# A change to a kernel

A Trainium2 kernel in raw Bass. Each change is traced through the code before it is run; then its result is given, and at the end why.

## The inputs

From the reference program:

~~~python
kernel_name = 'mk_cond_resid_d4_seqx_r4_0424c8'
~~~

The reference program's inputs, by name, type and shape:

~~~text
x: float32 [8, 512, 256]
itok_B_0_2: int32 [8]
itok_B_0_30: int32 [8]
itok_B_0_7: int32 [8]
condB_zX: float32 [8]
condB_zY: float32 [8]
condB_zR: float32 [8]
L0_cond_W1: float32 [256, 64]
L0_cond_b1: float32 [64]
L0_cond_v: float32 [64]
L1_cond_W: float32 [32, 256, 256]
L1_cond_b: float32 [32, 256]
L2_cond_wi: float32 [1024, 256]
L2_cond_wo: float32 [256, 1024]
L2_cond_common_wi_a: float32 [16, 256]
L2_cond_common_wi_b: float32 [1024, 16]
L2_cond_common_wo_a: float32 [16, 1024]
L2_cond_common_wo_b: float32 [256, 16]
L2_cond_experts_wi_a: float32 [8, 16, 256]
L2_cond_experts_wi_b: float32 [8, 1024, 16]
L2_cond_experts_wo_a: float32 [8, 16, 1024]
L2_cond_experts_wo_b: float32 [8, 256, 16]
~~~

## The kernel

This version passes the check below. Parts that the changes do not touch are left out, as marked.

~~~python
from contextlib import ExitStack
import concourse.bass as bass
from concourse import mybir
F32 = mybir.dt.float32
F32R = mybir.dt.float32r
BF16 = mybir.dt.bfloat16
I32 = mybir.dt.int32
ALU = mybir.AluOpType
ACT = mybir.ActivationFunctionType
ds = bass.ds
P = 128
B, S, D = 8, 512, 256
A = 64
F = 1024
C = D // P
J = S // P
KF = F // P
LORA_ALPHA = 2.0
RC = 16
ND = D + 2
NCAT, NEXP = 31, 8
XR = 4
Q = 32
NEG = -1e30
CF_ID, CF_TOK = 0, P
CF_LO, CF_SIGN = CF_TOK + J, CF_TOK + J + 2 + 1
CF_CLO, CF_CSIGN, CF_PICK = CF_SIGN + 3, CF_SIGN + 3 + B, CF_SIGN + 3 + 2 * B
CF_N = CF_PICK + J
CB_ID, CB_LO, CB_UP = 0, P, 2 * P
CB_MASK = 3 * P
CB_HOT = CB_MASK + 3 * J
CB_CSEL = CB_HOT + B
CB_N = CB_CSEL + P
GROUPS = [range(0, 2), range(2, B)]
EX = P + 1
WS = 4
EARLY = 6
ALPHA_N = D + F
BETA_N = F + D
def need(eng, sem, value):
    if isinstance(value, int) and value <= 0:
        return
    eng.wait_ge(sem, value)
def build(nc, xT_d, xn_d, cf_d, cb_d, typeq_d, types_d, ids_d, z_d, w1_d, b1v_d, wc_d, bc_d, wi_d, wo_d,
          la_common_d, la_expert_d, lb_common_d, lb_expert_d, out_d):
    with ExitStack() as ctx:
        def sb(name, shape, dt=F32):
            return ctx.enter_context(nc.sbuf_tensor(name, shape, dt))
        def bank(name):
            return ctx.enter_context(nc.psum_tensor(name, [P, S], F32))
        def sem(name):
            return ctx.enter_context(nc.semaphore(name))
        cf = sb("cf", [P, CF_N])
        cb = sb("cb", [P, CB_N], BF16)
# ... lines 55 to 59 left out
        rowc = sb("rowc", [P, 4])
# ... lines 61 to 73 left out
        diagterm = sb("diagterm", [P, 2, B, P], BF16)
        m3 = [sb(f"m3{g}", [P, S + J], BF16) for g in range(2)]
        scol = [sb(f"scol{g}", [P, J, 3 * Q]) for g in range(2)]
        e_in = sb("e_in", [P, 2, B, J])
        e_all = sb("e_all", [P, 2, B, J])
        zeros = sb("zeros", [P, S], BF16)
        lowest = sb("lowest", [P, 1])
        blockmax = sb("blockmax", [P, 2, J])
        maxcol = sb("maxcol", [P, 2, 1])
        maxtmp = sb("maxtmp", [P, J])
        coef = [sb(f"coef{g}", [P, S], F32R) for g in range(2)]
        e4_hi = sb("e4_hi", [P, J * EX], F32R)
        e4_lo = sb("e4_lo", [P, J * EX], F32R)
# ... lines 87 to 118 left out
        hid_lo = sb("hid_lo", [P, 2, S], F32R)
        x3 = sb("x3", [P, C, S])
        x3_next = sb("x3_next", [P, C, S])
        xT = scratch[:, :].rearrange("p (r c s) -> p r c s", r=XR, c=C)
        t_lin, t_quad, t_y, t_out = (xT[:, i] for i in range(4))
        rowbuf = [x2[:, :, :, :].rearrange("p a c s -> p (a c) s"), scratch[:, 0:4 * S].rearrange("p (a s) -> p a s", a=4)]
        negmax = sb("negmax", [3 * Q, S + J])
        rest = sb("rest", [3 * Q, S + J])
        mid = sb("mid", [3 * Q, S + J], BF16)
        xb = [bank("xb0"), bank("xb1")]
        tb_ = ctx.enter_context(nc.psum_tensor("tb", [P, C, S], F32))
        ob = ctx.enter_context(nc.psum_tensor("ob", [P, C, S], F32))
        rb = [bank("rb0"), bank("rb1")]
        names = """ld_cf ld_cb ld_types ld_z ld_w1 ld_wi ld_wo ld_common ld_xn ld_wc ld_lora ld_ids
        proj_mm score_mm turned tanh_done scol_done sel_done m3_done srow_used
        spread_mm e_in_done e_done coef_raw_done coef_hi_done coef_done
        carry_mm logit_mm num_mm turn_mm l1_mm fold_mm hid_mm out_mm
        h_hi_done exp_done c_hi_done x1_hi_done x2_done x2_hi_done hid_hi_done w_hi_done lin_done wc_hi_done
        h_lo_done e4_hi_done e4_lo_done c_done p_hi_done p_lo_done x1_done x1_lo_done x2_lo_done hid_lo_done w_sum_done
        x3_done quad_done out_done dve_step den_step prod_done
        zeros_done warm_zero end_out end_x3 end_lin end_y end_stored e4_zero ones_done lora_hi_done lora_done wc_res_done wc_lo_done w_lo_done srow_step pick_started mid_done mid_placed row_types y_done near_done shifted diag_step diag_done types_done stored""".split()
        s = {n: sem(n) for n in names}
        end_shifted = [sem(f"end_shifted{c}") for c in range(C)]
        ld_xT = [sem(f"ld_xT{i}") for i in range(XR)]
        block = ctx.enter_context(nc.Block())
        FOLDS = [("wi", 0, 0), ("wi", 1, 0), ("wo", 0), ("wo", 1), ("wi", 0, 1), ("wi", 1, 1), ("wo", 2), ("wo", 3)]
        NFOLD = len(FOLDS)
        fold_at = {f: i for i, f in enumerate(FOLDS)}
        LORA = [(slice(0, D), slice(0, F)), (slice(D, D + F), slice(F, F + D))]
        def group(n):
            return 0 if isinstance(n, int) and n in GROUPS[0] else 1
        def score_bank(g):
            return ob[:, 1, :] if g else tb_[:, 0, :]
        def spread(e4):
            return e4[:, :].rearrange("p (j x) -> p j x", x=EX)[:, :, 0:P:J]
        def wfold(f, part):
            if f[0] == "wi":
                return {"raw": wi, "hi": wi_hi, "lo": wi_lo}[part][:, f[1], f[2] * S:(f[2] + 1) * S]
            return {"raw": wo, "hi": wo_hi, "lo": wo_lo}[part][:, 2 * f[1]:2 * f[1] + 2, :].rearrange("p k d -> p (k d)")
        def near_features(eng, b):
            eng.wait_ge(s["shifted"], 4 * 16 * (b + 1))
            for c in range(C):
                eng.tensor_tensor(x3_next[:, c, :], x3_next[:, c, :], x3[:, 1 - c, :], ALU.add).then_inc(s["near_done"], 1)
        def product(eng, b):
            eng.wait_ge(s["lin_done"], b + 1)
            eng.tensor_tensor(t_lin, t_lin, x3[:, :, :], ALU.mult).then_inc(s["prod_done"], 1)
        @block.sync
        def _(sp):
            def load_xT(b):
                if b >= XR:
                    sp.wait_ge(s["proj_mm"], b - XR + 1)
                sp.dma_start(xT[:, b % XR], xT_d[b]).then_inc(ld_xT[b % XR], 16)
            def load_xn(n, slot):
                if not (isinstance(n, int) and n < 2):
                    sp.wait_ge(s["h_hi_done"], n)
                    sp.wait_ge(s["x1_done"], J * (n - 1))
                sp.dma_start(xn[:, ds(slot, 1)], xn_d[ds(n, 1)].rearrange("b p j d -> p b j d")).then_inc(s["ld_xn"], 16)
            def load_wc(n, slot):
                cat = sp.value_load(ids[0:1, ds(n, 1)], min_val=0, max_val=NCAT)
                need(sp, s["x2_done"], C * (n - 1))
                need(sp, s["wc_lo_done"], n)
                sp.dma_start(wc_raw[:, :, :], wc_d[ds(cat, 1)].rearrange("e p c d -> (e p) c d")).then_inc(s["ld_wc"], 16)
                sp.dma_start(bc[:, ds(slot, 1)], bc_d[ds(cat, 1)].rearrange("e p c -> p e c")).then_inc(s["ld_wc"], 16)
            def load_lora(n):
                expert = sp.value_load(ids[0:1, ds(n + B, 1)], min_val=0, max_val=NEXP - 1)
                need(sp, s["lora_done"], 4 * n)
                for raw, expert_d in ((la_raw, la_expert_d), (lb_raw, lb_expert_d)):
                    sp.dma_start(raw[4 * RC:, :], expert_d[ds(expert, 1)].rearrange("e r n -> (e r) n")).then_inc(s["ld_lora"], 16)
# ... lines 187 to 212 left out
            def shifts(half):
                return (((slice(1, P), slice(0, P - 1)), (slice(0, 1), slice(0, 1))) if half == 0 else
                        ((slice(0, P - 1), slice(1, P)), (slice(P - 1, P), slice(P - 1, P))))
            def shift(b):
                sp.wait_ge(s["x3_done"], b + 1)
                for half in range(C):
                    for to, at in shifts(half):
                        sp.dma_start(x3_next[to, half, :], x3[at, 1 - half, :]).then_inc(s["shifted"], 16)
            def store(n):
                sp.wait_ge(s["out_done"], n + 1)
                sp.dma_start(out_d[ds(n, 1)].rearrange("b p c s -> (b p) c s"), t_out).then_inc(s["stored"], 16)
            def step(b, l3=True, xn_left=True):
                slot = b & 1
                load_lora(b + 1)
                if l3:
                    shift(b - 1)
                load_wc(b + 1, 1 - slot)
                if xn_left:
                    load_xn(b + 2, slot)
                if l3:
                    store(b - 1)
# ... lines 234 to 249 left out
        def _(pe):
            def split_matmul(out, w_hi, w_lo, x_hi, x_lo, first, last):
                pe.matmul(out, w_hi, x_hi, start=first, stop=False)
                pe.matmul(out, w_hi, x_lo, start=False, stop=False)
                return pe.matmul(out, w_lo, x_hi, start=False, stop=last)
            def project(b):
                pe.wait_ge(ld_xT[b % XR], 16 * (b // XR + 1))
                if b >= 2:
                    pe.wait_ge(s["scol_done"], b - 1)
                for c in range(C):
                    mm = pe.matmul(rb[b % 2][0:A, :], w1[:, c, :], xT[:, b % XR, c, :], start=c == 0, stop=c == C - 1)
                mm.then_inc(s["proj_mm"], 1)
            def score(b):
                pe.wait_ge(s["tanh_done"], b + 1)
                for j in range(J):
                    mm = pe.matmul(rb[b % 2][:, j:j + 1], tanhT[:, b % 2, j * P:(j + 1) * P], b1v[:, 1:2],
                                   start=True, stop=True)
                mm.then_inc(s["score_mm"], 1)
            def score_rows(g):
                pe.wait_ge(s["scol_done"], GROUPS[g].stop)
                for j in range(J):
                    mm = pe.transpose(score_bank(g)[0:3 * Q, j * P:(j + 1) * P], scol[g][:, j, :], cf[:, CF_ID:CF_ID + P])
                mm.then_inc(s["turned"], 1)
            def spread_maxima(g):
                pe.wait_ge(s["m3_done"], g + 1)
                pe.wait_ge(s["mid_placed"], g + 1)
                if g:
                    pe.wait_ge(s["x2_done"], C * 2)
                else:
                    pe.wait_ge(s["sel_done"], 1)
                blocks = m3[g][:, S:S + J]
                for b in GROUPS[g]:
                    pe.matmul(xb[1][:, b * J:(b + 1) * J], sel[:, b, :], blocks, start=True, stop=True)
                pe.matmul(xb[1][:, B * J:(B + 1) * J], cb[:, CB_CSEL:CB_CSEL + P], blocks, start=True, stop=True)
                pe.matmul(xb[0][:, :], cb[:, CB_CSEL:CB_CSEL + P], m3[g][:, 0:S], start=True, stop=True)\
                    .then_inc(s["spread_mm"], 1)
            def carry_sums(n):
                need(pe, s["x2_done"], C * n)
                if isinstance(n, int) and n == 0:
                    pe.wait_ge(s["ones_done"], 2)
                if isinstance(n, int) and n in (0, 2):
                    pe.wait_ge(s["coef_raw_done"], group(n) + 1)
                pe.wait_ge(s["e4_lo_done"], n + 1)
                pe.wait_ge(s["h_hi_done"], n + 1)
                pe.wait_ge(s["h_lo_done"], n + 1)
                for j in range(J):
                    cols = slice(j * P, (j + 1) * P)
                    mm = split_matmul(xb[0][:, 0:ND], e4_hi[:, cols], e4_lo[:, cols], h_hi[:, j, :], h_lo[:, j, :],
                                      j == 0, j == J - 1)
                mm.then_inc(s["carry_mm"], 1)
            def logits(n):
                need(pe, s["x2_done"], C * n)
                if isinstance(n, int) and n in (0, 2):
                    pe.wait_ge(s["e_in_done"], group(n) + 1)
                if isinstance(n, int) and n == 0:
                    pe.wait_ge(s["diag_done"], 1)
                pe.matmul(xb[1][:, :], sel[:, ds(n, 1), :].rearrange("p o m -> p (o m)"), m3[group(n)][:, 0:S],
                          start=True, stop=False)
                pe.matmul(xb[1][:, :], cb[:, CB_ID:CB_ID + P], diagmask[:, ds(n, 1), :].broadcast_to([P, J, P]),
                          start=False, stop=True).then_inc(s["logit_mm"], 1)
            def pool_block(n, j):
                if j == 0:
# ... lines 312 to 323 left out
            def turn(n, j):
                pe.wait_ge(s["x1_done"], J * n + j + 1)
                if j == 0:
                    pe.wait_ge(s["w_sum_done"], 2 if isinstance(n, int) and n == 0 else NFOLD * n + NFOLD // 2)
                for c in range(C):
                    mm = pe.transpose(tb_[:, c, j * P:(j + 1) * P], x1n[:, j, c * P:(c + 1) * P], cf[:, CF_ID:CF_ID + P])
                mm.then_inc(s["turn_mm"], 1)
            def layer1(n):
                pe.wait_ge(s["x1_hi_done"], n + 1)
                pe.wait_ge(s["x1_lo_done"], n + 1)
                pe.wait_ge(s["wc_hi_done"], n + 1)
                pe.wait_ge(s["wc_lo_done"], n + 1)
                for co in range(C):
                    for c in range(C):
                        cols = slice(co * P, (co + 1) * P)
                        mm = split_matmul(xb[co][:, :], wc_hi[:, c, cols], wc_lo[:, c, cols], x1_hi[:, c, :], x1_lo[:, c, :],
                                          c == 0, c == C - 1)
                    mm.then_inc(s["l1_mm"], 1)
            def fold(n, f):
                i = fold_at[f]
                if i in (0, 2):
                    pe.wait_ge(s["lora_done"], 4 * n + i + 2)
                first = isinstance(n, int) and n == 0
                if i in ((2, 3) if first else (NFOLD // 2, NFOLD // 2 + 1)):
                    pe.wait_ge(s["x1_lo_done"], n + 1)
                elif first and i < 2:
                    pe.wait_ge(s["srow_used"], 1)
                else:
                    pe.wait_ge(s["w_sum_done"], NFOLD * n + i - 1)
                if f[0] == "wi":
                    mm = pe.matmul(tb_[:, i % 2, :], la[:, f[1] * P:(f[1] + 1) * P], lb[:, f[2] * S:(f[2] + 1) * S],
                                   start=True, stop=True)
                else:
                    for k in range(2):
                        kf = 2 * f[1] + k
                        mm = pe.matmul(tb_[:, i % 2, k * D:(k + 1) * D], la[:, D + kf * P:D + (kf + 1) * P], lb[:, F:F + D],
                                       start=True, stop=True)
                mm.then_inc(s["fold_mm"], 1)
# ... lines 362 to 377 left out
            def output(b, k):
# ... lines 379 to 388 left out
                for c in range(C):
# ... lines 390 to 392 left out
                    if c == 0 and k == KF - 1 and isinstance(b, int) and b == B - 1:
                        mm.then_inc(s["end_out"], 1)
                mm.then_inc(s["out_mm"], 1)
            def keep_warm(count):
                for _ in range(count):
                    pe.matmul(ob[:, 0, :], zeros[:, 0:P], zeros[:, :], start=True, stop=True)
            pe.wait_ge(s["warm_zero"], 1)
            keep_warm(8)
            pe.wait_ge(s["ld_w1"], 32)
# ... lines 402 to 405 left out
            pe.wait_ge(s["ld_cf"], 16)
            score_rows(0)
            project(2)
            project(3)
            score(2)
            score(3)
            project(4)
            keep_warm(4)
            spread_maxima(0)
            project(5)
            carry_sums(0)
            logits(0)
            score(4)
            fold(0, FOLDS[0])
            fold(0, FOLDS[1])
            pool_block(0, 0)
            pool_block(0, 1)
            score(5)
            pool_block(0, 2)
# ... lines 425 to 494 left out
        def _(act):
            def split_h(n):
                act.wait_ge(s["ld_xn"], 16 * (n + 1))
                need(act, s["num_mm"], J * n)
                act.activation(h_hi[:, :, 0:D], xn[:, ds(n & 1, 1)].rearrange("p o j d -> p (o j) d"),
                               ACT.Copy).then_inc(s["h_hi_done"], 1)
            def exps(n):
                act.wait_ge(s["logit_mm"], n + 1)
                need(act, s["p_lo_done"], n)
                for l in range(J):
                    act.activation(p_raw[:, 0, l * P:(l + 1) * P], xb[1][:, l * P:(l + 1) * P], ACT.Exp,
                                   bias=scol[group(n)][:, l, ds(n, 1)]).then_inc(s["exp_done"], 1)
            def round_carry(n):
                act.wait_ge(s["carry_mm"], n + 1)
                need(act, s["num_mm"], J * n)
                act.activation(cs[:, :], xb[0][:, 0:ND], ACT.Copy,
                               scale=cf[:, ds(n + CF_CSIGN, 1)]).then_inc(s["c_hi_done"], 1)
            def spread_exps(g):
                act.wait_ge(s["e_in_done"], g + 1)
                bs = GROUPS[g]
                act.activation(e_all[:, g, bs.start:bs.stop], e_in[:, g, bs.start:bs.stop], ACT.Exp).then_inc(s["e_done"], 1)
                act.activation(p_raw[:, 1, :], xb[0][:, :], ACT.Exp, bias=maxcol[:, g]).then_inc(s["coef_raw_done"], 1)
            def round_coef(g):
                act.wait_ge(s["coef_raw_done"], g + 1)
                act.activation(coef[g][:, :], p_raw[:, 1, :], ACT.Copy,
                               scale=cf[:, CF_SIGN + 2:CF_SIGN + 3]).then_inc(s["coef_hi_done"], 1)
            def start_pick(g):
                act.wait_ge(s["row_types"], 1)
                act.wait_ge(s["srow_step"], 2 * g + 1)
                if g:
                    act.wait_ge(s["m3_done"], g)
                act.activation(negmax[:, 0:S], rowbuf[g][0:3 * Q, 0, :], ACT.Copy,
                               scale=rowc[0:3 * Q, 0:1]).then_inc(s["pick_started"], 1)
            def place_mid(g):
                act.wait_ge(s["mid_done"], g + 1)
                act.activation(m3[g][Q:2 * Q, :], mid[Q:2 * Q, :], ACT.Copy).then_inc(s["mid_placed"], 1)
            def split_x1(n):
                act.wait_ge(s["turn_mm"], J * (n + 1))
                need(act, s["l1_mm"], C * n)
                act.activation(x1_hi[:, :, :], tb_[:, :, :], ACT.Copy).then_inc(s["x1_hi_done"], 1)
            def bias_x2(n):
                need(act, s["x3_done"], n - 1)
                for c in range(C):
                    act.wait_ge(s["l1_mm"], C * n + c + 1)
                    act.activation(x2[:, ds(n & 1, 1), c, :].rearrange("p o s -> p (o s)"), xb[c][:, :], ACT.Identity,
                                   bias=bc[:, ds(n & 1, 1), c]).then_inc(s["x2_done"], 1)
            def split_wc(n):
                act.wait_ge(s["wc_res_done"], 2 * (n + 1))
                need(act, s["l1_mm"], C * n)
                act.activation(wc_hi[:, :, :], wc_raw[:, :, :], ACT.Copy).then_inc(s["wc_hi_done"], 1)
            def round_lora(n, g):
                if g == 0:
                    act.wait_ge(s["ld_lora"], 2 * 16 * (n + 1))
                need(act, s["fold_mm"], NFOLD * n - 2 + 2 * g)
                for i, cols in enumerate(LORA[g]):
                    part, raw = ((la, la_raw), (lb, lb_raw))[i]
                    act.activation(part[:, cols], raw[:, cols], ACT.Copy,
                                   scale=cf[:, CF_SIGN + i:CF_SIGN + i + 1]).then_inc(s["lora_hi_done"], 1)
            def relu_hidden(b, k):
                act.wait_ge(s["hid_mm"], KF * b + k + 1)
                need(act, s["out_mm"], KF * b + k - 1)
                act.activation(hid_hi[:, k % 2, :], rb[k % 2][:, :], ACT.Relu).then_inc(s["hid_hi_done"], 1)
            def split_w(n, i):
                act.wait_ge(s["w_sum_done"], NFOLD * n + i + 1)
                used = KF * n - (KF // 2 if i < NFOLD // 2 else 0)
                need(act, s["hid_mm"] if FOLDS[i][0] == "wi" else s["out_mm"], used)
                act.activation(wfold(FOLDS[i], "hi"), w_sum[:, i % WS, :], ACT.Copy).then_inc(s["w_hi_done"], 1)
            def linear(b):
                act.wait_ge(s["x3_done"], b + 1)
                need(act, s["quad_done"], b)
                if isinstance(b, int) and b == 0:
                    act.wait_ge(s["m3_done"], 2)
                act.activation(t_lin, x3[:, :, :], ACT.Identity, bias=zc[:, 1, ds(b, 1)],
                               scale=zc[:, 2, ds(b, 1)]).then_inc(s["lin_done"], 1)
            def tanh(b):
                act.wait_ge(s["proj_mm"], b + 1)
                if b >= 2:
                    act.wait_ge(s["score_mm"], b - 1)
                act.activation(tanhT[:, b % 2, :], rb[b % 2][0:A, :], ACT.Tanh, bias=b1v[:, 0:1]).then_inc(s["tanh_done"], 1)
            act.wait_ge(s["ld_w1"], 32)
            tanh(0)
            tanh(1)
            split_h(0)
            act.wait_ge(s["ld_cf"], 16)
            start_pick(0)
            tanh(2)
            tanh(3)
            act.wait_ge(s["ld_common"], 2 * 16)
            round_lora(0, 0)
            tanh(4)
            place_mid(0)
            spread_exps(0)
            round_coef(0)
            tanh(5)
            round_carry(0)
            exps(0)
            split_wc(0)
            round_lora(0, 1)
            split_w(0, 0)
            split_w(0, 1)
            tanh(6)
            split_x1(0)
            tanh(7)
            split_h(1)
            split_w(0, 2)
            bias_x2(0)
            split_w(0, 3)
            def step(b, last=False, h_left=True):
                n = b + 1
                first = isinstance(b, int) and b == 0
# ... lines 605 to 660 left out
        def _(v):
            steps = [0]
            def link(ins):
                ins.then_inc(s["dve_step"], 1)
                steps[0] += 1
                v.wait_ge(s["dve_step"], steps[0])
            def scores_in(b):
                g = group(b)
                v.wait_ge(s["score_mm"], b + 1)
                src = rb[b % 2][:, 0:J].rearrange("p (j o) -> p j o", o=1).broadcast_to([P, J, 3])
                v.tensor_copy(scol[g][:, :, b:b + 2 * Q + 1:Q], src).then_inc(s["scol_done"], 1)
            def types_masks():
# ... lines 673 to 677 left out
                link(v.tensor_scalar(batc[:, 2], batc[:, 3], -1.0, 1.0, ALU.mult, ALU.add))
                v.tensor_scalar(batneg[:, :, :], batc[:, 0:3], NEG, None, ALU.mult).then_inc(s["types_done"], 1)
                link(v.tensor_copy(typeq[:, :], typeq_i[:, :]))
                for col in range(2):
# ... lines 682 to 684 left out
                link(v.tensor_scalar(rowneg[:, :], rowc[:, 0:3], NEG, None, ALU.mult))
                v.tensor_scalar(rowc[:, 0:3], rowc[:, 0:3], -1.0, None, ALU.mult).then_inc(s["row_types"], 1)
                v.wait_ge(s["row_types"], 1)
                v.wait_ge(s["ld_cb"], 16)
                link(v.tensor_scalar(blockneg[:, :], cb[:, CB_MASK:CB_MASK + J], rowneg[:, 0:1], None, ALU.mult))
                for t in (1, 2):
                    link(v.scalar_tensor_tensor(out=blockneg[:, :], in0=cb[:, CB_MASK + t * J:CB_MASK + (t + 1) * J],
                                                scalar=rowneg[:, t:t + 1], in1=blockneg[:, :], op0=ALU.mult, op1=ALU.add))
                q3 = slice(3 * Q, 4 * Q)
                for g in range(2):
                    link(v.tensor_copy(m3[g][q3, 0:S].rearrange("p (j t) -> p j t", j=J),
                                       blockneg[q3, :].rearrange("p (j o) -> p j o", o=1).broadcast_to([Q, J, P])))
                    link(v.memset(m3[g][q3, S:S + J], 0.0))
            def counts():
                v.wait_ge(s["ld_cf"], 16)
                link(v.tensor_tensor(cnt_a[:, :], batc[:, 0], batc[:, 1], ALU.subtract))
                link(v.tensor_scalar(cnt_b[:, :], batc[:, 1], float(S + 1), None, ALU.mult))
                link(v.scalar_tensor_tensor(out=cnt_b[:, :], in0=batc[:, 2], scalar=float(S - 1), in1=cnt_b[:, :],
                                            op0=ALU.mult, op1=ALU.add))
                for j in range(J):
                    link(v.scalar_tensor_tensor(out=cnt[:, :, j], in0=cnt_a[:, :], scalar=cf[:, CF_TOK + j:CF_TOK + j + 1],
                                                in1=cnt_b[:, :], op0=ALU.mult, op1=ALU.add))
            def reaction():
                v.wait_ge(s["ld_z"], 16)
                link(v.tensor_tensor(zc[:, 0], z[:, 0], z[:, 1], ALU.add))
                link(v.tensor_scalar(zc[:, 1], zc[:, 0], -2.0, 1.0, ALU.mult, ALU.add))
                link(v.tensor_tensor(zc[:, 1], zc[:, 1], z[:, 2], ALU.add))
                link(v.tensor_scalar(zc[:, 2], z[:, 2], -1.0, None, ALU.mult))
            rows = slice(0, 3 * Q)
            def row_maxima(g):
                premax, postmax = (rowbuf[g][rows, i, :] for i in range(2))
                srow = score_bank(g)[rows, :]
                floor = lowest[rows, :].broadcast_to([3 * Q, S])
                v.wait_ge(s["turned"], g + 1)
                v.tensor_tensor_scan(premax, srow, floor, -3e38, ALU.max, ALU.max).then_inc(s["srow_step"], 1)
                v.tensor_tensor_scan(postmax[:, ::-1], srow[:, ::-1], floor, -3e38, ALU.max, ALU.max)\
                    .then_inc(s["srow_step"], 1)
                v.tensor_reduce(blockmax[rows, g, :], srow.rearrange("p (j t) -> p j t", j=J), mybir.AxisListType.X,
                                ALU.max).then_inc(s["srow_used"], 1)
                v.wait_ge(s["srow_used"], g + 1)
                link(v.tensor_scalar(negmax[:, S:S + J], blockmax[rows, g, :], -1.0, None, ALU.mult))
            def others_maxima(g):
                premax, postmax, exmax = (rowbuf[g][rows, i, :] for i in range(3))
                v.wait_ge(s["srow_step"], 2 * (g + 1))
                link(v.tensor_tensor(exmax[:, 1:S - 1], premax[:, 0:S - 2], postmax[:, 2:S], ALU.max))
                link(v.tensor_copy(exmax[:, 0:1], postmax[:, 1:2]))
                link(v.tensor_copy(exmax[:, S - 1:S], premax[:, S - 2:S - 1]))
            def pick_maxima(g):
                premax, postmax, exmax = (rowbuf[g][rows, i, :] for i in range(3))
                out = negmax[:, 0:S]
                v.wait_ge(s["pick_started"], g + 1)
                link(v.scalar_tensor_tensor(out=out, in0=postmax, scalar=rowc[rows, 1:2], in1=out, op0=ALU.mult, op1=ALU.add))
                link(v.scalar_tensor_tensor(out=out, in0=exmax, scalar=rowc[rows, 2:3], in1=out, op0=ALU.mult, op1=ALU.add))
            def part_maxima(g):
                link(v.tensor_copy(m3[g][rows, :], negmax[:, :]))
                link(v.tensor_tensor(rest[:, :], negmax[:, :], m3[g][rows, :], ALU.subtract))
                v.tensor_copy(mid[:, :], rest[:, :]).then_inc(s["mid_done"], 1)
                v.wait_ge(s["mid_done"], g + 1)
                link(v.tensor_tensor(rest[:, :], rest[:, :], mid[:, :], ALU.subtract))
                v.tensor_copy(m3[g][2 * Q:3 * Q, :], rest[2 * Q:3 * Q, :]).then_inc(s["m3_done"], 1)
            def spread_in(g):
                bs = GROUPS[g]
                v.wait_ge(s["spread_mm"], g + 1)
                link(v.tensor_tensor(maxtmp[:, :], xb[1][:, B * J:(B + 1) * J], cf[:, CF_PICK:CF_PICK + J], ALU.mult))
                link(v.tensor_reduce(maxcol[:, g], maxtmp[:, :], mybir.AxisListType.X, ALU.add))
                v.tensor_tensor(e_in[:, g, bs.start:bs.stop], xb[1][:, bs.start * J:bs.stop * J].rearrange("p (b j) -> p b j", j=J),
                                scol[g][:, :, bs.start:bs.stop].rearrange("p j b -> p b j"), ALU.add).then_inc(s["e_in_done"], 1)
            def split_coef(g):
                v.wait_ge(s["coef_hi_done"], g + 1)
                v.scalar_tensor_tensor(out=coef[g][:, :], in0=p_raw[:, 1, :], scalar=cf[:, CF_LO + 2:CF_LO + 3],
                                       in1=coef[g][:, :].bitcast(F32), op0=ALU.mult, op1=ALU.add).then_inc(s["coef_done"], 1)
            def spread_e(n):
                if isinstance(n, int) and n in (0, 2):
                    v.wait_ge(s["e_done"], group(n) + 1)
                    v.wait_ge(s["e4_zero"], 2)
                need(v, s["carry_mm"], n)
                e = e_all[:, group(n), ds(n, 1), :].rearrange("p o j -> p (o j)").rearrange("p (j o) -> p j o", o=1)\
                    .broadcast_to([P, J, Q])
                v.tensor_scalar(spread(e4_hi), e, 1.0, None, ALU.mult).then_inc(s["e4_hi_done"], 1)
                v.wait_ge(s["e4_hi_done"], n + 1)
                v.tensor_tensor(spread(e4_lo), e, spread(e4_hi).bitcast(F32), ALU.subtract).then_inc(s["e4_lo_done"], 1)
            def split_carry(n):
                v.wait_ge(s["c_hi_done"], n + 1)
                v.scalar_tensor_tensor(out=cs[:, :], in0=xb[0][:, 0:ND], scalar=cf[:, ds(n + CF_CLO, 1)],
                                       in1=cs[:, :].bitcast(F32), op0=ALU.mult, op1=ALU.add).then_inc(s["c_done"], 1)
            def split_p(n):
                v.wait_ge(s["exp_done"], J * (n + 1))
                need(v, s["num_mm"], J * n)
                v.tensor_copy(p_hi[:, :], p_raw[:, 0, :]).then_inc(s["p_hi_done"], 1)
                v.wait_ge(s["p_hi_done"], n + 1)
                v.tensor_tensor(p_lo[:, :], p_raw[:, 0, :], p_hi[:, :].bitcast(F32), ALU.subtract).then_inc(s["p_lo_done"], 1)
            def finish_x1(n, j):
                v.wait_ge(s["num_mm"], J * n + j + 1)
                v.tensor_tensor(den[:, 0, j:j + 1], xb[j % 2][:, D:D + 1], cnt[:, ds(n, 1), j], ALU.mult).then_inc(s["den_step"], 1)
                v.wait_ge(s["den_step"], 2 * (J * n + j) + 1)
                v.reciprocal(den[:, 1, j:j + 1], den[:, 0, j:j + 1]).then_inc(s["den_step"], 1)
                v.wait_ge(s["den_step"], 2 * (J * n + j) + 2)
                need(v, s["turn_mm"], J * (n - 1) + j + 1)
                v.scalar_tensor_tensor(out=x1n[:, j, :], in0=xb[j % 2][:, 0:D], scalar=den[:, 1, j:j + 1],
                                       in1=xn[:, ds(n & 1, 1), j, :].rearrange("p o d -> p (o d)"), op0=ALU.mult,
                                       op1=ALU.add).then_inc(s["x1_done"], 1)
            def split_lora(n, g):
                for i, cols in enumerate(LORA[g]):
                    part, raw = ((la, la_raw), (lb, lb_raw))[i]
                    v.wait_ge(s["lora_hi_done"], 4 * n + 2 * g + i + 1)
                    v.scalar_tensor_tensor(out=part[:, cols], in0=raw[:, cols], scalar=cf[:, CF_LO + i:CF_LO + i + 1],
                                           in1=part[:, cols].bitcast(F32), op0=ALU.mult, op1=ALU.add).then_inc(s["lora_done"], 1)
            def split_x1(n):
                v.wait_ge(s["x1_hi_done"], n + 1)
                need(v, s["l1_mm"], C * n)
                v.tensor_tensor(x1_lo[:, :, :], tb_[:, :, :], x1_hi[:, :, :].bitcast(F32), ALU.subtract).then_inc(s["x1_lo_done"], 1)
            def split_x2(n, chunks=range(C)):
                need(v, s["hid_mm"], KF * n)
                for c in chunks:
                    x2_c = x2[:, ds(n & 1, 1), c, :].rearrange("p o s -> p (o s)")
                    v.wait_ge(s["x2_done"], C * n + c + 1)
                    v.tensor_scalar(x2_hi[:, c, :], x2_c, 1.0, None, ALU.mult).then_inc(s["x2_hi_done"], 1)
                    v.wait_ge(s["x2_hi_done"], C * n + c + 1)
                    v.tensor_tensor(x2_lo[:, c, :], x2_c, x2_hi[:, c, :].bitcast(F32), ALU.subtract).then_inc(s["x2_lo_done"], 1)
            def add_w(n, i):
                v.wait_ge(s["fold_mm"], NFOLD * n + i + 1)
                need(v, s["w_hi_done"], NFOLD * n + i - WS + 1)
                need(v, s["w_lo_done"], NFOLD * n + i - WS + 1)
                v.scalar_tensor_tensor(out=w_sum[:, i % WS, :], in0=tb_[:, i % 2, :], scalar=LORA_ALPHA,
                                       in1=wfold(FOLDS[i], "raw"), op0=ALU.mult, op1=ALU.add).then_inc(s["w_sum_done"], 1)
            def split_hidden(b, k):
                v.wait_ge(s["hid_hi_done"], KF * b + k + 1)
                need(v, s["out_mm"], KF * b + k - 1)
                v.scalar_tensor_tensor(out=hid_lo[:, k % 2, :], in0=rb[k % 2][:, :], scalar=0.0, in1=hid_hi[:, k % 2, :].bitcast(F32),
                                       op0=ALU.max, op1=ALU.subtract).then_inc(s["hid_lo_done"], 1)
            def finish_x3(b):
                v.wait_ge(s["out_mm"], KF * (b + 1))
                need(v, s["lin_done"], b)
                need(v, s["y_done"], 3 * b)
                need(v, s["prod_done"], b)
                need(v, s["near_done"], C * b)
                need(v, s["quad_done"], b)
                v.tensor_tensor(x3[:, :, :], ob[:, :, :], x2[:, ds(b & 1, 1)].rearrange("p o c s -> p (o c) s"),
                                ALU.add).then_inc(s["x3_done"], 1)
            def quadratic(b):
                v.wait_ge(s["prod_done"], b + 1)
                v.wait_ge(s["near_done"], C * (b + 1))
                need(v, s["out_done"], b)
                v.scalar_tensor_tensor(out=t_quad, in0=x3_next[:, :, :], scalar=z[:, 0, ds(b, 1)], in1=t_lin, op0=ALU.mult,
                                       op1=ALU.add).then_inc(s["quad_done"], 1)
            def finish_out(b):
                v.wait_ge(s["y_done"], 3 * (b + 1))
                v.wait_ge(s["quad_done"], b + 1)
                need(v, s["stored"], 16 * b)
                v.scalar_tensor_tensor(out=t_out, in0=t_y, scalar=z[:, 1, ds(b, 1)], in1=t_quad, op0=ALU.mult,
                                       op1=ALU.add).then_inc(s["out_done"], 1)
            def finish_last():
# ... lines 837 to 844 left out
                    v.tensor_tensor(x3[:, c, :], ob[:, c, :], x2[:, b % 2, c, :], ALU.add).then_inc(s["end_x3"], 1)
                v.wait_ge(s["out_done"], b)
                v.wait_ge(s["end_x3"], C)
                for c in range(C):
                    v.wait_ge(s["end_lin"], c + 1)
                    link(v.tensor_tensor(t_lin[:, c, :], t_lin[:, c, :], x3[:, c, :], ALU.mult))
                    link(v.scalar_tensor_tensor(out=t_quad[:, c, :], in0=x3[:, 1 - c, :], scalar=z_x, in1=t_lin[:, c, :],
                                                op0=ALU.mult, op1=ALU.add))
                v.wait_ge(s["stored"], 16 * b)
                for c in (1, 0):
                    v.wait_ge(s["end_y"], 3 * (c + 1))
                    link(v.scalar_tensor_tensor(out=t_quad[:, c, :], in0=t_y[:, c, :], scalar=z_y, in1=t_quad[:, c, :],
                                                op0=ALU.mult, op1=ALU.add))
                    v.wait_ge(end_shifted[c], 2 * 16)
                    v.scalar_tensor_tensor(out=t_out[:, c, :], in0=x3_next[:, c, :], scalar=z_x, in1=t_quad[:, c, :],
                                           op0=ALU.mult, op1=ALU.add).then_inc(s["out_done"], 1)
            v.memset(zeros[:, :], 0.0).then_inc(s["warm_zero"], 1)
            v.memset(scol[0][:, :, :], 0.0).then_inc(s["zeros_done"], 1)
            v.memset(scol[1][:, :, :], 0.0).then_inc(s["zeros_done"], 1)
            v.memset(lowest[:, :], -3e38).then_inc(s["zeros_done"], 1)
            types_masks()
            counts()
            v.wait_ge(s["zeros_done"], 3)
            scores_in(0)
            scores_in(1)
            row_maxima(0)
            others_maxima(0)
            pick_maxima(0)
            scores_in(2)
            scores_in(3)
            part_maxima(0)
            spread_in(0)
            spread_e(0)
            split_lora(0, 0)
            split_coef(0)
            split_carry(0)
            scores_in(4)
            split_p(0)
            v.wait_ge(s["ld_wi"], 16)
            add_w(0, 0)
            finish_x1(0, 0)
            finish_x1(0, 1)
            scores_in(5)
# ... lines 888 to 902 left out
            def step(b, last=False, e_left=True):
# ... lines 904 to 944 left out
                    pick_maxima(1)
                else:
                    quadratic(b - 1)
                split_hidden(b, 6)
                split_x1(n)
                if first:
                    part_maxima(1)
                split_hidden(b, 7)
                if not first:
                    finish_out(b - 1)
                split_x2(n)
                add_w(n, 4)
                add_w(n, 5)
# ... lines 958 to 970 left out
        def _(pool):
            def add_residual(n):
                pool.wait_ge(s["ld_wc"], 32 * (n + 1))
                for c in range(C):
                    diag = wc_raw[:, c, c * P:(c + 1) * P]
                    pool.tensor_tensor(diag, diag, cf[:, CF_ID:CF_ID + P], ALU.add).then_inc(s["wc_res_done"], 1)
            def split_wc(n):
                pool.wait_ge(s["wc_hi_done"], n + 1)
                need(pool, s["l1_mm"], C * n)
                pool.tensor_tensor(wc_lo[:, :, :], wc_raw[:, :, :], wc_hi[:, :, :].bitcast(F32), ALU.subtract).then_inc(s["wc_lo_done"], 1)
            def split_w(n, i):
                pool.wait_ge(s["w_hi_done"], NFOLD * n + i + 1)
                pool.tensor_tensor(wfold(FOLDS[i], "lo"), w_sum[:, i % WS, :], wfold(FOLDS[i], "hi").bitcast(F32),
                                   ALU.subtract).then_inc(s["w_lo_done"], 1)
            def along_tokens(b):
                pool.wait_ge(s["x3_done"], b + 1)
                need(pool, s["out_done"], b)
                ends = ((0, 1), (S - 1, S - 2))
                for t, at in ends:
                    pool.tensor_tensor(t_y[:, :, t:t + 1], x3[:, :, at:at + 1], x3[:, :, at:at + 1],
                                       ALU.add).then_inc(s["y_done"], 1)
                pool.tensor_tensor(t_y[:, :, 1:S - 1], x3[:, :, 0:S - 2], x3[:, :, 2:S], ALU.add).then_inc(s["y_done"], 1)
            def split_h(n):
                pool.wait_ge(s["h_hi_done"], n + 1)
                need(pool, s["num_mm"], J * n)
                pool.tensor_tensor(h_lo[:, :, 0:D], xn[:, ds(n & 1, 1)].rearrange("p o j d -> p (o j) d"),
                                   h_hi[:, :, 0:D].bitcast(F32), ALU.subtract).then_inc(s["h_lo_done"], 1)
            def diagonal_masks():
                pool.wait_ge(s["types_done"], 1)
                terms = (diagmask[:, :, :], diagterm[:, 0], diagterm[:, 1])
                for t, col in enumerate((CB_LO, CB_UP, CB_ID)):
                    pool.tensor_tensor(terms[t], cb[:, col:col + P].rearrange("p (o m) -> p o m", o=1).broadcast_to([P, B, P]),
                                       batneg[:, t].rearrange("p (b o) -> p b o", o=1).broadcast_to([P, B, P]),
                                       ALU.mult).then_inc(s["diag_step"], 1)
                pool.wait_ge(s["diag_step"], 3)
                pool.tensor_tensor(diagmask[:, :, :], diagmask[:, :, :], terms[1], ALU.add).then_inc(s["diag_step"], 1)
                pool.wait_ge(s["diag_step"], 4)
                pool.tensor_tensor(diagmask[:, :, :], diagmask[:, :, :], terms[2], ALU.add).then_inc(s["diag_done"], 1)
            pool.memset(h_lo[:, :, D:ND].bitcast(F32), 0.0).then_inc(s["ones_done"], 1)
            pool.memset(h_hi[:, :, D:ND].bitcast(F32), 1.0).then_inc(s["ones_done"], 1)
            pool.memset(e4_hi[:, :].bitcast(F32), 0.0).then_inc(s["e4_zero"], 1)
            pool.memset(e4_lo[:, :].bitcast(F32), 0.0).then_inc(s["e4_zero"], 1)
            pool.wait_ge(s["ld_cb"], 16)
            pool.tensor_copy(sel[:, :, :], cb[:, CB_HOT:CB_HOT + B].rearrange("p (k o) -> p k o", o=1)
                             .broadcast_to([P, B, P])).then_inc(s["sel_done"], 1)
            diagonal_masks()
            split_h(0)
            pool.wait_ge(s["ld_cf"], 16)
            add_residual(0)
            split_wc(0)
            split_w(0, 0)
            split_w(0, 1)
            split_h(1)
            for i in range(2, EARLY):
                split_w(0, i)
            def step(b, last=False, h_left=True):
                n = b + 1
                for i in range(EARLY, NFOLD):
# ... lines 1029 to 1058 left out
                    pool.tensor_tensor(t_y[:, c, to], x3[:, c, before], x3[:, c, behind], ALU.add).then_inc(s["end_y"], 1)
def kernel(**inputs):
# ... lines 1061 to 1066 left out
    def halves(x, axis):
        x = np.moveaxis(x, axis, -1)
        x = np.moveaxis(x.reshape(x.shape[:-1] + (P, C)), -1, -2)
        return np.moveaxis(x, (-2, -1), (axis, axis + 1))
# ... lines 1071 to 1078 left out
    cb = np.zeros((P, CB_N), np.float32)
# ... lines 1080 to 1124 left out
    for name in ("la_common", "lb_common"):
        arrays[name] = np.tile(arrays[name], (4, 1))
    for name in ("la_expert", "lb_expert"):
        arrays[name] = np.tile(arrays[name], (1, 4, 1))
    nc = bacc.Bacc("TRN2", target_bir_lowering=False, num_devices=1)
    feed, args = {}, []
    for name, array in arrays.items():
        array = np.ascontiguousarray(array)
        feed[f"{name}_dram"] = array
        args.append(nc.dram_tensor(f"{name}_dram", array.shape, mybir.dt.from_np(array.dtype), kind="ExternalInput").ap())
    out = nc.dram_tensor("out_dram", (B, P, C, S), F32, kind="ExternalOutput").ap()
# ... lines 1136 to 1139 left out
~~~

## The check

Each version is built for the chip and then run in the instruction-level simulator with its race detector on. The run must end, and the outputs must be finite and agree with the reference within bounds. A version can fail by a data race, a semaphore race, a deadlock, NaN or inf, wrong values, a read of memory that it has not written, or a refusal by the build. The simulator fills memory that was never written with NaN and refuses most reads of bytes that still belong to an earlier tile. The race detector takes semaphore waits and drains, with what follows from them, as order. Queue order serves between TensorE's matmuls and transposes, except in the row-tile case below; on another engine it does not order a compute instruction's write after an earlier compute instruction's read, whatever the distance. It also counts as data races, when nothing orders them, two engines on one PSUM bank and 32-partition quadrant, reads included; two matmuls from different row tiles of one tiling mode into one bank and quadrant; and two Pool instructions in which different Q7 cores both read or both write the same 16 partitions, the cores being counted from each operand's start partition. A wait on an engine's compute instruction covers its earlier compute instructions. Most reads of SBUF or PSUM bytes last written under another tensor's name are refused, padding included.

## Change 1, to the kernel above

~~~diff
--- before.py
+++ after.py
@@ -77,6 +77,8 @@
         e_in = sb("e_in", [P, 2, B, J])
         e_all = sb("e_all", [P, 2, B, J])
         zeros = sb("zeros", [P, S], BF16)
+        tanh_warm = sb("tanh_warm", [P, 1])
+        sel_f = sb("sel_f", [P, 3, P])
         lowest = sb("lowest", [P, 1])
         blockmax = sb("blockmax", [P, 2, J])
         maxcol = sb("maxcol", [P, 2, 1])
@@ -122,7 +124,7 @@
         xT = scratch[:, :].rearrange("p (r c s) -> p r c s", r=XR, c=C)
         t_lin, t_quad, t_y, t_out = (xT[:, i] for i in range(4))
         rowbuf = [x2[:, :, :, :].rearrange("p a c s -> p (a c) s"), scratch[:, 0:4 * S].rearrange("p (a s) -> p a s", a=4)]
-        negmax = sb("negmax", [3 * Q, S + J])
+        negmax = sb("negmax", [P, S + J])
         rest = sb("rest", [3 * Q, S + J])
         mid = sb("mid", [3 * Q, S + J], BF16)
         xb = [bank("xb0"), bank("xb1")]
@@ -136,7 +138,7 @@
         h_hi_done exp_done c_hi_done x1_hi_done x2_done x2_hi_done hid_hi_done w_hi_done lin_done wc_hi_done
         h_lo_done e4_hi_done e4_lo_done c_done p_hi_done p_lo_done x1_done x1_lo_done x2_lo_done hid_lo_done w_sum_done
         x3_done quad_done out_done dve_step den_step prod_done
-        zeros_done warm_zero end_out end_x3 end_lin end_y end_stored e4_zero ones_done lora_hi_done lora_done wc_res_done wc_lo_done w_lo_done srow_step pick_started mid_done mid_placed row_types y_done near_done shifted diag_step diag_done types_done stored""".split()
+        zeros_done warm_zero end_out end_x3 end_lin end_y end_stored e4_zero ones_done lora_hi_done lora_done wc_res_done wc_lo_done w_lo_done srow_step pick_started mid_done mid_placed negmax_done sel_f_done row_types y_done near_done shifted diag_step diag_done types_done stored""".split()
         s = {n: sem(n) for n in names}
         end_shifted = [sem(f"end_shifted{c}") for c in range(C)]
         ld_xT = [sem(f"ld_xT{i}") for i in range(XR)]
@@ -271,12 +273,18 @@
                     mm = pe.transpose(score_bank(g)[0:3 * Q, j * P:(j + 1) * P], scol[g][:, j, :], cf[:, CF_ID:CF_ID + P])
                 mm.then_inc(s["turned"], 1)
             def spread_maxima(g):
+                if g == 0:
+                    pe.wait_ge(s["negmax_done"], 1)
+                    pe.wait_ge(s["sel_f_done"], 4)
+                    blocks = negmax[:, S:S + J]
+                    for b in GROUPS[0]:
+                        pe.matmul(xb[1][:, b * J:(b + 1) * J], sel_f[:, b, :], blocks, start=True, stop=True)
+                    pe.matmul(xb[1][:, B * J:(B + 1) * J], sel_f[:, 2, :], blocks, start=True, stop=True)
+                    pe.matmul(xb[0][:, :], sel_f[:, 2, :], negmax[:, 0:S], start=True, stop=True).then_inc(s["spread_mm"], 1)
+                    return
                 pe.wait_ge(s["m3_done"], g + 1)
                 pe.wait_ge(s["mid_placed"], g + 1)
-                if g:
-                    pe.wait_ge(s["x2_done"], C * 2)
-                else:
-                    pe.wait_ge(s["sel_done"], 1)
+                pe.wait_ge(s["x2_done"], C * 2)
                 blocks = m3[g][:, S:S + J]
                 for b in GROUPS[g]:
                     pe.matmul(xb[1][:, b * J:(b + 1) * J], sel[:, b, :], blocks, start=True, stop=True)
@@ -409,12 +417,11 @@
             project(3)
             score(2)
             score(3)
+            spread_maxima(0)
             project(4)
-            keep_warm(4)
-            spread_maxima(0)
-            project(5)
             carry_sums(0)
             logits(0)
+            project(5)
             score(4)
             fold(0, FOLDS[0])
             fold(0, FOLDS[1])
@@ -523,7 +530,7 @@
                 act.wait_ge(s["srow_step"], 2 * g + 1)
                 if g:
                     act.wait_ge(s["m3_done"], g)
-                act.activation(negmax[:, 0:S], rowbuf[g][0:3 * Q, 0, :], ACT.Copy,
+                act.activation(negmax[0:3 * Q, 0:S], rowbuf[g][0:3 * Q, 0, :], ACT.Copy,
                                scale=rowc[0:3 * Q, 0:1]).then_inc(s["pick_started"], 1)
             def place_mid(g):
                 act.wait_ge(s["mid_done"], g + 1)
@@ -571,6 +578,8 @@
                 if b >= 2:
                     act.wait_ge(s["score_mm"], b - 1)
                 act.activation(tanhT[:, b % 2, :], rb[b % 2][0:A, :], ACT.Tanh, bias=b1v[:, 0:1]).then_inc(s["tanh_done"], 1)
+            act.wait_ge(s["warm_zero"], 1)
+            act.activation(tanh_warm[:, :], zeros[:, 0:1], ACT.Tanh)
             act.wait_ge(s["ld_w1"], 32)
             tanh(0)
             tanh(1)
@@ -581,14 +590,14 @@
             tanh(3)
             act.wait_ge(s["ld_common"], 2 * 16)
             round_lora(0, 0)
+            spread_exps(0)
             tanh(4)
             place_mid(0)
-            spread_exps(0)
             round_coef(0)
-            tanh(5)
             round_carry(0)
             exps(0)
             split_wc(0)
+            tanh(5)
             round_lora(0, 1)
             split_w(0, 0)
             split_w(0, 1)
@@ -691,10 +700,10 @@
                     link(v.scalar_tensor_tensor(out=blockneg[:, :], in0=cb[:, CB_MASK + t * J:CB_MASK + (t + 1) * J],
                                                 scalar=rowneg[:, t:t + 1], in1=blockneg[:, :], op0=ALU.mult, op1=ALU.add))
                 q3 = slice(3 * Q, 4 * Q)
-                for g in range(2):
-                    link(v.tensor_copy(m3[g][q3, 0:S].rearrange("p (j t) -> p j t", j=J),
+                for tile in (m3[0], m3[1], negmax):
+                    link(v.tensor_copy(tile[q3, 0:S].rearrange("p (j t) -> p j t", j=J),
                                        blockneg[q3, :].rearrange("p (j o) -> p j o", o=1).broadcast_to([Q, J, P])))
-                    link(v.memset(m3[g][q3, S:S + J], 0.0))
+                    link(v.memset(tile[q3, S:S + J], 0.0))
             def counts():
                 v.wait_ge(s["ld_cf"], 16)
                 link(v.tensor_tensor(cnt_a[:, :], batc[:, 0], batc[:, 1], ALU.subtract))
@@ -722,7 +731,7 @@
                 v.tensor_reduce(blockmax[rows, g, :], srow.rearrange("p (j t) -> p j t", j=J), mybir.AxisListType.X,
                                 ALU.max).then_inc(s["srow_used"], 1)
                 v.wait_ge(s["srow_used"], g + 1)
-                link(v.tensor_scalar(negmax[:, S:S + J], blockmax[rows, g, :], -1.0, None, ALU.mult))
+                link(v.tensor_scalar(negmax[rows, S:S + J], blockmax[rows, g, :], -1.0, None, ALU.mult))
             def others_maxima(g):
                 premax, postmax, exmax = (rowbuf[g][rows, i, :] for i in range(3))
                 v.wait_ge(s["srow_step"], 2 * (g + 1))
@@ -731,13 +740,16 @@
                 link(v.tensor_copy(exmax[:, S - 1:S], premax[:, S - 2:S - 1]))
             def pick_maxima(g):
                 premax, postmax, exmax = (rowbuf[g][rows, i, :] for i in range(3))
-                out = negmax[:, 0:S]
+                out = negmax[rows, 0:S]
                 v.wait_ge(s["pick_started"], g + 1)
                 link(v.scalar_tensor_tensor(out=out, in0=postmax, scalar=rowc[rows, 1:2], in1=out, op0=ALU.mult, op1=ALU.add))
-                link(v.scalar_tensor_tensor(out=out, in0=exmax, scalar=rowc[rows, 2:3], in1=out, op0=ALU.mult, op1=ALU.add))
-            def part_maxima(g):
-                link(v.tensor_copy(m3[g][rows, :], negmax[:, :]))
-                link(v.tensor_tensor(rest[:, :], negmax[:, :], m3[g][rows, :], ALU.subtract))
+                v.scalar_tensor_tensor(out=out, in0=exmax, scalar=rowc[rows, 2:3], in1=out, op0=ALU.mult, op1=ALU.add)\
+                    .then_inc(s["negmax_done"], 1)
+            def part_high(g):
+                v.wait_ge(s["negmax_done"], g + 1)
+                link(v.tensor_copy(m3[g][rows, :], negmax[rows, :]))
+                link(v.tensor_tensor(rest[:, :], negmax[rows, :], m3[g][rows, :], ALU.subtract))
+            def part_rest(g):
                 v.tensor_copy(mid[:, :], rest[:, :]).then_inc(s["mid_done"], 1)
                 v.wait_ge(s["mid_done"], g + 1)
                 link(v.tensor_tensor(rest[:, :], rest[:, :], mid[:, :], ALU.subtract))
@@ -872,12 +884,13 @@
             pick_maxima(0)
             scores_in(2)
             scores_in(3)
-            part_maxima(0)
+            part_high(0)
             spread_in(0)
             spread_e(0)
-            split_lora(0, 0)
+            part_rest(0)
             split_coef(0)
             split_carry(0)
+            split_lora(0, 0)
             scores_in(4)
             split_p(0)
             v.wait_ge(s["ld_wi"], 16)
@@ -948,7 +961,8 @@
                 split_hidden(b, 6)
                 split_x1(n)
                 if first:
-                    part_maxima(1)
+                    part_high(1)
+                    part_rest(1)
                 split_hidden(b, 7)
                 if not first:
                     finish_out(b - 1)
@@ -1010,11 +1024,19 @@
             pool.memset(h_hi[:, :, D:ND].bitcast(F32), 1.0).then_inc(s["ones_done"], 1)
             pool.memset(e4_hi[:, :].bitcast(F32), 0.0).then_inc(s["e4_zero"], 1)
             pool.memset(e4_lo[:, :].bitcast(F32), 0.0).then_inc(s["e4_zero"], 1)
+            pool.memset(sel_f[:, :, :], 0.0).then_inc(s["sel_f_done"], 1)
             pool.wait_ge(s["ld_cb"], 16)
+            pool.wait_ge(s["sel_f_done"], 1)
+            pool.tensor_copy(sel_f[0:Q, 0:2, :], cb[0:Q, CB_HOT:CB_HOT + 2].rearrange("p (k o) -> p k o", o=1)
+                             .broadcast_to([Q, 2, P])).then_inc(s["sel_f_done"], 1)
+            for i, quadrant in enumerate((slice(0, Q), slice(3 * Q, P))):
+                pool.wait_ge(s["sel_f_done"], 2 + i)
+                pool.tensor_copy(sel_f[quadrant, 2, :], cb[quadrant, CB_CSEL:CB_CSEL + P]).then_inc(s["sel_f_done"], 1)
+            pool.wait_ge(s["sel_f_done"], 4)
             pool.tensor_copy(sel[:, :, :], cb[:, CB_HOT:CB_HOT + B].rearrange("p (k o) -> p k o", o=1)
                              .broadcast_to([P, B, P])).then_inc(s["sel_done"], 1)
+            split_h(0)
             diagonal_masks()
-            split_h(0)
             pool.wait_ge(s["ld_cf"], 16)
             add_residual(0)
             split_wc(0)
~~~

### Trace

1. Hunks in order.
- New SBUF `tanh_warm` [P,1] and `sel_f` [P,3,P], both fp32 (4 + 1536 bytes per partition).
- `negmax` grows from 96 to 128 partitions, with the same bytes per partition.
- New semaphores `negmax_done` and `sel_f_done`.
- `spread_maxima(0)` gets its own fp32 path. Its waits on `m3_done`, `mid_placed` and `sel_done` go.
- PE order: `spread_maxima(0)` before `project(4)`, then `carry_sums(0)`, `logits(0)`, `project(5)`; `keep_warm(4)` dropped.
- ACT: `start_pick` sliced; a warm-up tanh; `spread_exps(0)` before `tanh(4)` and `place_mid(0)`; `tanh(5)` after `split_wc(0)`.
- DVE: the quadrant-3 fill also covers `negmax`; the row slices are explicit; `pick_maxima` increments `negmax_done`; `part_maxima` is split into `part_high` and `part_rest`, with `part_rest(0)` after `spread_e(0)`; `split_lora(0, 0)` comes later.
- Pool: `sel_f` is built with four increments; `split_h(0)` precedes `diagonal_masks()`.

2. `sel_f` and `tanh_warm`. The memset of `sel_f` gives 1, the copy to [0:32, 0:2] gives 2, [0:32, 2] gives 3 and [96:128, 2] gives 4. The waits are 1, then 2 and 3 in the loop (`2 + i`), then 4 before the `sel` copy. The copy that starts at partition 96 counts its cores from there, so cores 0 and 1 write what cores 6 and 7 zeroed. `pool.wait_ge(s["sel_f_done"], 3)` separates them. The final wait for 4 separates its read of `cb[96:128]` from the full-width `sel` copy. The warm-up tanh reads `zeros` after `warm_zero` reaches 1, and nothing reads its output. These hold.

3. `negmax` as a matmul operand. Are all 128 partitions written before PE reads? Rows 96..127 come from `types_masks`, columns 0:S and S:S+J. Rows 0..95 come from ACT's `start_pick`, the two DVE picks, and `negmax[rows, S:S+J]` in `row_maxima`. PE waits `negmax_done >= 1`, which is carried by the last pick; that wait covers DVE's earlier instructions, and DVE itself waited on `pick_started`. Both operands are fp32 and each output is at most 512 columns in one bank. In value, one fp32 row b stands in for the high, mid and low rows b, b+32 and b+64. Rows 32..95 of `sel_f` are zero, so nothing is counted three times. The block mask in rows 96..127 comes through CSEL. The two batch selectors read only S:S+J, where quadrant 3 is zero. The contents of `cb` are partly left out.

4. Is `negmax` overwritten too early for group 1? `start_pick(1)` waits `m3_done >= 1`. `part_rest(0)` follows `spread_in(0)`, which waited `spread_mm >= 1`, so the PE read is finished. Closed.

5. Deadlock check. PE `spread_maxima(0)` needs DVE `pick_maxima(0)`, which needs ACT `start_pick(0)`, which needs `srow_step` 1 from `row_maxima(0)`. That needs `turned` from `score_rows(0)`, issued earlier. ACT `spread_exps(0)` needs `e_in_done` 1, which follows `spread_mm`. `carry_sums(0)` needs `coef_raw_done` 1 and `e4_lo_done` 1, both reachable. `tanh(4)` needs `proj_mm` 5, from `project(4)` before `carry_sums`. `place_mid(0)` needs `mid_done` 1 from `part_rest(0)`, which needs only earlier DVE work. `round_coef`, `round_carry` and `exps(0)` then run. `tanh(5)` needs `proj_mm` 6, from `project(5)` after `logits(0)`. DVE `scores_in(4)` needs `score_mm` 5, from `score(4)`, which needs `tanh_done` 5, from `tanh(4)`. No cycle among these.

6. PSUM banks. `carry_sums(0)` overwrites `xb[0]` after `coef_raw_done` 1, so ACT's Exp read is complete. `logits(0)` overwrites `xb[1]` after `e_in_done` 1, so the DVE reads are complete. `project(5)` writes `rb[1]` after `scol_done` 4, which covers the read for batch 3. These are ordered.

7. Removed wait on `sel_done`. Who now orders `sel` before `logits(0)`? `pe.wait_ge(s["diag_done"], 1)` is incremented by a later Pool instruction than the `sel` copy, so it covers the copy.

8. Removed waits on `m3_done` and `mid_placed`. `logits(0)` still reads all 128 partitions of `m3[group(n)][:, 0:S]` with `sel`. The writers of `m3[0]` are:
- quadrant 3, in `types_masks`;
- rows 0..95, in `part_high(0)`;
- rows 32..63, rewritten by ACT `place_mid(0)`: `act.activation(m3[g][Q:2 * Q, :], mid[Q:2 * Q, :], ACT.Copy)`;
- rows 64..95, rewritten by DVE `part_rest(0)`: `v.tensor_copy(m3[g][2 * Q:3 * Q, :], ...).then_inc(s["m3_done"], 1)`.

Does another PE wait reach the last two? Those issued between `spread_maxima(0)` and `logits(0)` are:
- `project(4)`: `ld_xT[0]` and `scol_done >= 3`; the latter is met by `scores_in(2)`.
- `carry_sums(0)`: `ones_done` 2 (Pool); `coef_raw_done` 1, from ACT `spread_exps(0)`, now ahead of `place_mid(0)`; `e4_lo_done` 1, from DVE `spread_e(0)`, now ahead of `part_rest(0)`; `h_hi_done` 1, from an early ACT instruction; `h_lo_done` 1 (Pool).
- `logits(0)`: `e_in_done` 1, from `spread_in(0)`, ahead of `part_rest(0)`; `diag_done` 1 (Pool), which depends on `types_done` and early inputs.

Each covers only instructions before its own increment. The furthest point known on DVE is `spread_e(0)`, and on ACT `spread_exps(0)`. Neither rewrite is covered.

9. Could the opposite order exist, the rewrites waiting for the matmul? `place_mid(0)` waits only `mid_done` 1, and ACT's preceding `tanh(4)` waits `proj_mm` 5, before `logits(0)`. `part_rest(0)` waits only `mid_done` and DVE's own chain. `logit_mm` is first waited on in `exps(0)`, after `place_mid(0)`. So both writes are unordered with the PE read in either direction. If the read came first, rows b+32 and b+64 would hold rounded high copies and the logits would also be wrong.

10. Remaining places. For group 1, `spread_maxima(1)` keeps `m3_done` 2, `mid_placed` 2 and `x2_done` 4. `part_high(1)` followed by `part_rest(1)` equals the old body. The moved `split_lora(0, 0)` still precedes `fold(0, FOLDS[0])` through `lora_done` 2. `split_h(0)` on Pool now precedes the masks and still waits `h_hi_done` 1. The omitted parts of `step` and `pool_block` come after `logits(0)` in the PE queue and cannot order it.

11. Weighing. One fault was found: the shortened `spread_maxima(0)` drops the PE waits that covered the mid and low parts of `m3[0]`, while `logits(0)` still reads them and the new DVE and ACT orders put their writers after every signal PE waits on. The missing order is present on every schedule, and wrong logits would only follow from it. The forecast is a data race on `m3[0]`, PE against ACT and DVE.

Verdict before the run: it fails with a data race (chance of passing: 3 in 100).

### Result

The version failed with a data race.

~~~text
RaceCondition: Single-core race (core 0)
READ(m30) without proper synchronization with prior op WRITE(m30) which is Activation instruction #13, but this READ is only synchronized with Activation instructions through #11.
Prior Instruction I-1427 : ACT Activation wait:S[mid_done]>=1 out=[dt.bfloat16@m30_set+16512:[[516, 32], [1, 516]]] in=[dt.bfloat16@mid_set+16512:[[516, 32], [1, 516]], 0, 1, 0] func=ActivationFunctionType.Copy  update:S[mid_placed]++1
Current Instruction I-395 :  PE Matmult wait:S[diag_done]>=1 out=[dt.float32@xb1_set:[[512, 128], [1, 512]]] in=[dt.bfloat16@m30_set:[[516, 128], [1, 512]], dt.bfloat16@sel_set:[[1024, 128], [1, 128]]] start_tensor_calc=True stop_tensor_calc=False tile_size=(128, 128) tile_position=(0, 0) 
~~~

## Trying a fix

Step 8 found it. I-395 is the first matmul of `logits(0)`, reading `m30`; I-1427, Activation instruction #13, is `place_mid(0)`, and PE is synchronized only through #11. The patch adds that wait and one on `m3_done` for DVE's unreported rewrite.

~~~diff
--- before.py
+++ after.py
@@ -312,4 +312,6 @@
                 if isinstance(n, int) and n == 0:
                     pe.wait_ge(s["diag_done"], 1)
+                    pe.wait_ge(s["m3_done"], 1)
+                    pe.wait_ge(s["mid_placed"], 1)
                 pe.matmul(xb[1][:, :], sel[:, ds(n, 1), :].rearrange("p o m -> p (o m)"), m3[group(n)][:, 0:S],
                           start=True, stop=False)
~~~

`m3_done` 1 covers DVE through `part_rest(0)` and `mid_placed` 1 covers `place_mid(0)`, so all rows of `m3[0]` are final before `logits(0)`. The new risk is a deadlock, but `tanh(4)` needs only `project(4)` and `score(2)`, both earlier on PE, and `part_rest(0)` needs nothing from `logits(0)`. `logits(1)` follows in queue order. A second fault in left-out lines remains possible but unlikely. Chance of passing: 90 in 100.

The patched version passed the check.

The run confirms that the two waits close the race and bring no deadlock; the patched version was not run on a chip. The patch cures the fault with the order the matmul needs. It gives up only an overlap: `logits(0)`, and what follows it on PE, now waits for `part_rest(0)` and `place_mid(0)`, while `spread_maxima(0)` and `carry_sums(0)` may still run before them. The separate need for the `m3_done` wait was not run alone.

## Why change 1 failed

The deciding rule is the stated check, that semaphore waits and drains, with what follows from them, must cover a producer on another engine. Before the change, `spread_maxima(0)` waited for `m3_done` and `mid_placed` earlier in the PE queue, and `logits(0)` inherited both. The reordering matters too: with `place_mid(0)` still ahead of `spread_exps(0)`, and the last write of `m3[0]` on DVE still ahead of `spread_in(0)`, the waits for `coef_raw_done` and `e_in_done` would have covered both rewrites. The Trainium skill's architecture overview also says that engines run in parallel and that unsynced access is a real hazard. A chip would be exposed to it: an early read takes high-part copies where mid and low parts belong. No chip was run.

The trace in hindsight. The forecast was right. Step 8 decided it, by listing every PE wait up to `logits(0)`, and step 9 rightly ruled out the reverse order. The recounts hold: `sel_f_done` reaches 4, `project(5)` waits `scol_done` 4, and `fold(0, FOLDS[0])` waits `lora_done` 2. Step 7 holds as well: the patched version passes with no `sel_done` wait on that path. The patched version keeps the fp32 `negmax` path, the Pool build of `sel_f` and the reordered queues, which settles for this check the doubts of steps 2 to 6, including the left-out `cb` contents. The DVE half of the finding is not named by the message; it rests on the code, and the patched version closes it with `m3_done`.

To carry over. When a consumer is moved to a new source and its waits are dropped with the old one, list the later instructions on that queue that still read the old buffer, and check that each of its last writers is covered by some remaining wait.
